# Four-phase graph network: two-layer graph convolutions around adjacency-biased multi-head attention

A Trainium2 kernel in raw Bass, and a series of changes to it. Each change is traced through the code, then its result is given.

The kernel runs four phases in turn: an undirected graph convolution, two attention phases and a directed graph convolution, each after the first reading the DRAM tensor that the phase before it stored. A phase walks 32 groups of 256 tokens as two streams of 16 rounds, and `run_stages` gives the engines one common interleaved order of stages. SP loads `xin` and `adjin` and stores `xout`; Pool, ScalarE, VectorE and TensorE share normalisation, softmax, transposes and matrix products, the products with the weights being formed from float32r high and low parts. Most buffers belong to a stream, and each stream has one counting semaphore per compute engine, so a wait such as `DV("shift", i)` names one instruction of one round. Loads and stores have semaphores of their own that rise by 16 per transfer.

## The inputs

The reference program's inputs, by name, type and shape:

~~~text
x: float32 [128, 64, 384]
adj: float32 [128, 64, 64]
L0_gnn_W_left: float32 [2, 384, 384]
L0_gnn_W_right: float32 [2, 384, 384]
L0_gnn_W_lin: float32 [2, 384, 384]
L0_gnn_b_lin: float32 [2, 384]
L0_gnn_ln_a: float32 [2, 384]
L0_gnn_ln_b: float32 [2, 384]
L1_gnn_Wq: float32 [384, 384]
L1_gnn_Wk: float32 [384, 384]
L1_gnn_Wv: float32 [384, 384]
L1_gnn_bv: float32 [384]
L1_gnn_Wo: float32 [384, 384]
L1_gnn_bo: float32 [384]
L2_gnn_Wq: float32 [384, 384]
L2_gnn_Wk: float32 [384, 384]
L2_gnn_Wv: float32 [384, 384]
L2_gnn_bv: float32 [384]
L2_gnn_Wo: float32 [384, 384]
L2_gnn_bo: float32 [384]
L3_gnn_Wl: float32 [2, 384, 384]
L3_gnn_bl: float32 [2, 384]
L3_gnn_Ws: float32 [2, 384, 384]
L3_gnn_bs: float32 [2, 384]
L3_gnn_Wr: float32 [2, 384, 384]
L3_gnn_br: float32 [2, 384]
L3_gnn_ln_w: float32 [2, 384]
L3_gnn_ln_b: float32 [2, 384]
~~~

## The kernel

This version passes the check below. Parts that the changes do not touch are left out, as marked.

~~~python
from contextlib import ExitStack
import numpy as np
import concourse.bass as bass
from concourse import mybir
GRAPHS, NODES, FEAT = 128, 64, 384
P = 128
C = FEAT // P
T = 2
TOK = T * P
STREAMS = 2
GROUPS = GRAPHS * NODES // TOK
ITER = GROUPS // STREAMS
HEADS = 12
HD = FEAT // HEADS
HT = HEADS * T
HPC = P // HD
BANK = 512
MATS = 6
LN_EPS = 1e-5
LAG_GCN0, LAG_ATT, LAG_GCN3 = 12, 7, 12
ALU = mybir.AluOpType
ACT = mybir.ActivationFunctionType
F32 = mybir.dt.float32
F32R = mybir.dt.float32r
AX = mybir.AxisListType
class Count:
    def __init__(self, names):
        self.names = names
        self.place = {name: k + 1 for k, name in enumerate(names)}
    def __call__(self, name, i):
        return i * len(self.names) + self.place[name]
    def all_before(self, i):
        return i * len(self.names)
def stage_order(stages, lag):
    n = len(stages)
    for j in range(n):
        yield stages[j], 0, False
        yield stages[(j - lag) % n], 1, j < lag
def run_stages(eng, order, todo):
    order = [(todo[stage], s, late) for stage, s, late in order if stage in todo]
    for stage, s, late in order:
        if not late:
            stage(s, 0)
    with eng.Fori(1, ITER) as i:
        for stage, s, late in order:
            stage(s, i - 1 if late else i)
    for stage, s, late in order:
        if late:
            stage(s, ITER - 1)
def head_tile(t, h):
    return (h % HPC) * T * C + t * C + h // HPC
def exact_product(nc, out, terms):
    for k, (lhs_hi, lhs_lo, rhs_hi, rhs_lo) in enumerate(terms):
        nc.tensor.matmul(out, lhs_hi, rhs_hi, start=(k == 0), stop=False)
        nc.tensor.matmul(out, lhs_hi, rhs_lo, start=False, stop=False)
        last = nc.tensor.matmul(out, lhs_lo, rhs_hi, start=False, stop=(k == len(terms) - 1))
    return last
class Shared:
    pass
def weight_split(nc, g, phase, n_mats, act, dve):
    if act is not None:
        act.wait_ge(g.weights_in[phase], 16)
        for m in range(n_mats):
            nc.scalar.activation(g.w_hi[:, m], g.w_raw[:, m], ACT.Copy).then_inc(g.hi_split[phase], 1)
    if dve is not None:
        dve.wait_ge(g.weights_in[phase], 16)
        for m in range(n_mats):
            dve.wait_ge(g.hi_split[phase], m + 1)
            nc.vector.tensor_tensor(g.w_lo[:, m], g.w_raw[:, m], g.w_hi[:, m].bitcast(F32),
                                    ALU.subtract).then_inc(g.lo_split[phase], 1)
def move_program(nc, sp, g, phase, n_mats, rows, x_in, x_out, adj_list, bufs, sems, x_free, adj_free, x_new):
    for dst, src in rows:
        sp.dma_start(dst, src.partition_broadcast(P)).then_inc(sems.params_in, 16)
    def load(s, i):
        group = i * STREAMS + s
        sp.dma_start(bufs[s].xin[:], x_in[group]).then_inc(sems.x_in[s], 16)
        for k, a in enumerate(adj_list):
            sp.dma_start(bufs[s].adjin[:, k], a[group]).then_inc(sems.adj_in[s], 16)
    def store(s, i):
        x_new(s, i)
        sp.dma_start(x_out[i * STREAMS + s], bufs[s].xout[:]).then_inc(sems.stored[s], 16)
    for s in range(STREAMS):
        load(s, 0)
    if phase + 1 < len(g.weights):
        sp.wait_ge(g.hi_split[phase], n_mats)
        sp.wait_ge(g.lo_split[phase], n_mats)
        nxt = g.weights[phase + 1]
        sp.dma_start(g.w_raw[:, :nxt.shape[1]], nxt).then_inc(g.weights_in[phase + 1], 16)
    with sp.Fori(1, ITER) as i:
        for s in range(STREAMS):
            x_free(s, i - 1)
            adj_free(s, i - 1)
            load(s, i)
        for s in range(STREAMS):
            store(s, i - 1)
    for s in range(STREAMS):
        store(s, ITER - 1)
    for s in range(STREAMS):
        sp.wait_ge(sems.stored[s], 16 * ITER)
class Sems:
    pass
class Buf:
    pass
def phase_sems(nc, ctx, phase):
    m = Sems()
    def sem(name):
        return ctx.enter_context(nc.semaphore(f"{name}_{phase}"))
    m.params_in = sem("params_in")
    m.start_zero = sem("start_zero")
    m.factor_set = sem("factor_set")
    m.x_in, m.adj_in, m.stored, m.pe_done, m.act_done, m.dve_done, m.pool_done = (
        [sem(f"{name}{s}") for s in range(STREAMS)]
        for name in ("x_in", "adj_in", "stored", "pe_done", "act_done", "dve_done", "pool_done"))
    return m
def attention_phase(nc, g, phase, bias_times, x_in, x_out, adj, bv, bo):
    SCALE = float(FEAT) ** -0.5
    WQ, WK, WV, WO = range(4)
# ... lines 118 to 120 left out
    PE = Count(["hT", "q", "k", "v", "scores", "pt0", "pt1", "pt2", "pt3", "pt4", "pt5", "pv", "out"])
    AC = Count(["h", "hT_hi", "q", "e", "pt0", "pt2", "pt4", "oT_hi"])
    DV = Count(["stats", "aggr", "var", "shift", "hT_lo", "k", "v", "s", "max", "absmax", "diff", "sum", "rsum",
                "factor", "p", "pt1", "pt3", "pt5", "oT_lo", "xout"])
    PO = Count(["bias", "xb", "rstd", "p"])
    with ExitStack() as ctx:
        def sb(name, shape, dt=F32):
            return ctx.enter_context(nc.sbuf_tensor(f"{name}_{phase}", shape, dt))
        sems = phase_sems(nc, ctx, phase)
        pe_done, act_done, dve_done, pool_done = sems.pe_done, sems.act_done, sems.dve_done, sems.pool_done
        bv_row = sb("bv_row", [P, FEAT])
        bo_row = sb("bo_row", [P, FEAT])
        bias_factor = sb("bias_factor", [P, T, NODES])
        bufs = []
        for s in range(STREAMS):
            b = Buf()
            b.xin = sb(f"xin{s}", [P, T, FEAT])
            b.adjin = sb(f"adjin{s}", [P, 1, T, NODES])
            b.xb = sb(f"xb{s}", [P, T, FEAT])
            b.bias = sb(f"bias{s}", [P, T, NODES])
# ... lines 141 to 167 left out
        @block.sync
        def _(sp):
            def x_free(s, i):
                sp.wait_ge(act_done[s], AC("h", i))
                sp.wait_ge(pool_done[s], PO("xb", i))
            def x_new(s, i):
                sp.wait_ge(dve_done[s], DV("xout", i))
            move_program(nc, sp, g, phase, 4, [(bv_row[:], bv), (bo_row[:], bo)], x_in, x_out, [adj], bufs,
                         sems, x_free, lambda s, i: None, x_new)
        @block.gpsimd
        def _(pool):
            pool.wait_ge(sems.params_in, 32)
            nc.gpsimd.memset(bias_factor[:], bias_times / SCALE).then_inc(sems.factor_set, 1)
            pool.wait_ge(sems.factor_set, 1)
            def norm(s, i):
                b = bufs[s]
                pool.wait_ge(dve_done[s], DV.all_before(i))
                pool.wait_ge(sems.adj_in[s], 16 * (i + 1))
                pool.wait_ge(sems.x_in[s], 16 * (i + 1))
                nc.gpsimd.tensor_tensor(b.bias[:], b.adjin[:, 0], bias_factor[:], ALU.mult)\
                    .then_inc(pool_done[s], 1)
                nc.gpsimd.tensor_tensor(b.xb[:], b.xin[:], bo_row[:].unsqueeze(1).broadcast_to([P, T, FEAT]),
                                        ALU.add).then_inc(pool_done[s], 1)
                pool.wait_ge(dve_done[s], DV("var", i))
                nc.gpsimd.tensor_tensor(b.rstd[:], b.rstd[:], g.neg_half[:, 0:T],
                                        ALU.pow).then_inc(pool_done[s], 1)
                pool.wait_ge(pool_done[s], PO("rstd", i))
            def soft_c(s, i):
                b = bufs[s]
                pool.wait_ge(dve_done[s], DV("factor", i))
                nc.gpsimd.tensor_tensor(b.p[NODES:P, :, NODES:P], b.s[NODES:P],
                                        b.factor[NODES:P].unsqueeze(2).broadcast_to([NODES, HT, NODES]),
                                        ALU.mult).then_inc(pool_done[s], 1)
                pool.wait_ge(pool_done[s], PO("p", i))
            run_stages(pool, order, {"norm": norm, "soft_c": soft_c})
        @block.scalar
        def _(act):
            weight_split(nc, g, phase, 4, act, None)
            def norm(s, i):
                b = bufs[s]
                act.wait_ge(dve_done[s], DV("shift", i))
                for t in range(T):
                    ins = nc.scalar.activation(b.h[:, t], b.xin[:, t], ACT.Relu, bias=b.shift[:, t:t + 1],
                                               scale=b.rstd[:, t:t + 1])
                ins.then_inc(act_done[s], 1)
            def hT(s, i):
                b = bufs[s]
                act.wait_ge(pe_done[s], PE("hT", i))
                nc.scalar.activation(b.t_hi[:], b.ps_row, ACT.Copy).then_inc(act_done[s], 1)
            def q(s, i):
                b = bufs[s]
                act.wait_ge(pe_done[s], PE("q", i))
                nc.scalar.activation(b.q[:], b.ps_row2, ACT.Copy).then_inc(act_done[s], 1)
            def soft_b(s, i):
                b = bufs[s]
                act.wait_ge(dve_done[s], DV("diff", i))
                nc.scalar.activation(b.s[:], b.s[:], ACT.Exp, scale=SCALE).then_inc(act_done[s], 1)
            def pt(u):
                def stage(s, i):
                    b = bufs[s]
                    act.wait_ge(pe_done[s], PE(f"pt{u}", i))
                    nc.scalar.activation(b.pT[:, 4 * u:4 * u + 4], b.ps[:, u % 4, :], ACT.Copy)\
                        .then_inc(act_done[s], 1)
                return stage
            def pv(s, i):
                b = bufs[s]
                act.wait_ge(pe_done[s], PE("pv", i))
                nc.scalar.activation(b.t_hi[:], b.ps_row2, ACT.Copy).then_inc(act_done[s], 1)
            run_stages(act, order, {"norm": norm, "hT": hT, "q": q, "soft_b": soft_b, "pt0": pt(0),
                                    "pt2": pt(2), "pt4": pt(4), "pv": pv})
        @block.vector
        def _(dve):
            weight_split(nc, g, phase, 4, None, dve)
            for s in range(STREAMS):
                nc.vector.memset(bufs[s].p[:], 0.0).then_inc(sems.start_zero, 1)
            dve.wait_ge(sems.params_in, 32)
            dve.wait_ge(sems.start_zero, STREAMS)
            def norm(s, i):
                b = bufs[s]
                dve.wait_ge(sems.x_in[s], 16 * (i + 1))
                for t in range(T):
                    ins = nc.vector.bn_stats(b.st[:, t], b.xin[:, t])
                ins.then_inc(dve_done[s], 1)
                dve.wait_ge(dve_done[s], DV("stats", i))
                nc.vector.memset(g.pad[:], 0.0)
                for t in range(T):
                    ins = nc.vector.bn_aggr(b.mv[:, t], b.st[:, t])
                ins.then_inc(dve_done[s], 1)
                dve.wait_ge(dve_done[s], DV("aggr", i))
                nc.vector.tensor_scalar(b.rstd[:], b.mv[:, :, 1], LN_EPS, None, ALU.add)\
                    .then_inc(dve_done[s], 1)
                dve.wait_ge(pool_done[s], PO("rstd", i))
                nc.vector.scalar_tensor_tensor(b.shift[:], b.mv[:, :, 0], -1.0, b.rstd[:], ALU.mult,
                                               ALU.mult).then_inc(dve_done[s], 1)
            def hT(s, i):
                b = bufs[s]
                dve.wait_ge(act_done[s], AC("hT_hi", i))
                nc.vector.tensor_tensor(b.t_lo[:], b.ps_row, b.t_hi[:].bitcast(F32), ALU.subtract)\
                    .then_inc(dve_done[s], 1)
            def k(s, i):
                b = bufs[s]
                dve.wait_ge(pe_done[s], PE("k", i))
                nc.vector.tensor_copy(b.k[:], b.ps_row).then_inc(dve_done[s], 1)
            def v(s, i):
                b = bufs[s]
                dve.wait_ge(pe_done[s], PE("v", i))
                nc.vector.tensor_tensor(b.v[:], b.ps[:, 2:4, 0:FEAT],
                                        bv_row[:].unsqueeze(1).broadcast_to([P, T, FEAT]),
                                        ALU.add).then_inc(dve_done[s], 1)
            def soft_a(s, i):
                b = bufs[s]
                dve.wait_ge(pe_done[s], PE("scores", i))
                dve.wait_ge(pool_done[s], PO("bias", i))
                for t in range(T):
                    ins = nc.vector.tensor_tensor(
                        b.s[:].rearrange("p (r t c) k -> p r t c k", r=HPC, t=T)[:, :, t], b.ps_s[:, :, t],
                        b.bias[:, t:t + 1].unsqueeze(1).broadcast_to([P, HPC, C, NODES]), ALU.add)
                ins.then_inc(dve_done[s], 1)
                dve.wait_ge(dve_done[s], DV("s", i))
                nc.vector.tensor_reduce(b.max[:], b.s[:], AX.X, ALU.max).then_inc(dve_done[s], 1)
# ... lines 288 to 294 left out
            def soft_c(s, i):
                b = bufs[s]
                dve.wait_ge(act_done[s], AC("e", i))
                nc.vector.tensor_reduce(b.sum[:], b.s[:], AX.X, ALU.add).then_inc(dve_done[s], 1)
                dve.wait_ge(dve_done[s], DV("sum", i))
                nc.vector.reciprocal(b.rsum[:], b.sum[:]).then_inc(dve_done[s], 1)
                dve.wait_ge(dve_done[s], DV("rsum", i))
                nc.vector.scalar_tensor_tensor(b.factor[:], b.absmax[:], 0.0, b.rsum[:], ALU.not_equal,
                                               ALU.mult).then_inc(dve_done[s], 1)
                dve.wait_ge(dve_done[s], DV("factor", i))
                nc.vector.tensor_tensor(b.p[0:NODES, :, 0:NODES], b.s[0:NODES],
                                        b.factor[0:NODES].unsqueeze(2).broadcast_to([NODES, HT, NODES]),
                                        ALU.mult).then_inc(dve_done[s], 1)
            def pt(u):
                def stage(s, i):
                    b = bufs[s]
                    dve.wait_ge(pe_done[s], PE(f"pt{u}", i))
                    nc.vector.tensor_copy(b.pT[:, 4 * u:4 * u + 4],
                                          b.ps[:, u % 4, :].rearrange("p (h k) -> p h k", k=P))\
                        .then_inc(dve_done[s], 1)
                return stage
            def pv(s, i):
                b = bufs[s]
                dve.wait_ge(act_done[s], AC("oT_hi", i))
                nc.vector.tensor_tensor(b.t_lo[:], b.ps_row2, b.t_hi[:].bitcast(F32), ALU.subtract)\
                    .then_inc(dve_done[s], 1)
            def out(s, i):
                b = bufs[s]
                dve.wait_ge(pe_done[s], PE("out", i))
                dve.wait_ge(pool_done[s], PO("xb", i))
                dve.wait_ge(sems.stored[s], 16 * i)
                nc.vector.tensor_tensor(b.xout[:], b.ps[:, 0:2, 0:FEAT], b.xb[:], ALU.add)\
                    .then_inc(dve_done[s], 1)
            run_stages(dve, order, {"norm": norm, "hT": hT, "k": k, "v": v, "soft_a": soft_a,
                                    "soft_b": soft_b, "soft_c": soft_c, "pt1": pt(1), "pt3": pt(3),
                                    "pt5": pt(5), "pv": pv, "out": out})
        @block.tensor
        def _(pe):
            pe.wait_ge(g.hi_split[phase], 4)
            pe.wait_ge(g.lo_split[phase], 4)
            pe.wait_ge(g.const_in, g.const_count)
            def hT(s, i):
                b = bufs[s]
                pe.wait_ge(act_done[s], AC("h", i))
                pe.wait_ge(dve_done[s], DV.all_before(i))
                for c in range(C):
# ... lines 341 to 344 left out
            def project_T(b, out, m):
                for o in range(C):
                    mm = exact_product(nc, out[:, o], [
                        (g.w_hi[:, m, c, o * P:(o + 1) * P], g.w_lo[:, m, c, o * P:(o + 1) * P],
                         b.t_hi[:, c], b.t_lo[:, c]) for c in range(C)])
                return mm
            def project(b, banks, m):
                for t in range(T):
                    mm = exact_product(nc, b.ps[:, banks + t, 0:FEAT], [
                        (b.t_hi[:, c, t * P:(t + 1) * P], b.t_lo[:, c, t * P:(t + 1) * P],
                         g.w_hi[:, m, c], g.w_lo[:, m, c]) for c in range(C)])
                return mm
            def q(s, i):
                pe.wait_ge(act_done[s], AC("hT_hi", i))
                pe.wait_ge(dve_done[s], DV("hT_lo", i))
                project_T(bufs[s], bufs[s].ps_row2, WQ).then_inc(pe_done[s], 1)
            def k(s, i):
                project_T(bufs[s], bufs[s].ps_row, WK).then_inc(pe_done[s], 1)
            def v(s, i):
                pe.wait_ge(act_done[s], AC("q", i))
                project(bufs[s], 2, WV).then_inc(pe_done[s], 1)
# ... lines 366 to 378 left out
            def pt(u):
                def stage(s, i):
                    b = bufs[s]
                    if u == 0:
                        pe.wait_ge(dve_done[s], DV("p", i))
                        pe.wait_ge(pool_done[s], PO("p", i))
                    if u >= 4:
                        if u % 2 == 0:
# ... lines 387 to 405 left out
            def out(s, i):
                pe.wait_ge(act_done[s], AC("oT_hi", i))
                pe.wait_ge(dve_done[s], DV("oT_lo", i))
                project(bufs[s], 0, WO).then_inc(pe_done[s], 1)
# ... lines 410 to 412 left out
def gcn_phase(nc, g, phase, directed, x_in, x_out, adjs, params):
    TEMPER = float(np.sqrt(FEAT))
# ... lines 415 to 419 left out
    def both(names):
        return [f"{name}_{l}" for l in range(2) for name in names]
    if directed:
        PE = Count(both(["hT", "u", "aT", "agg0", "agg1", "lin"]))
        AC = Count(["h"] + both(["hT", "e", "bd", "agg0_hi", "agg1_hi", "z", "h_next"])[:-1])
        DV = Count(["stats", "aggr", "var", "shift"] + both(
# ... lines 426 to 428 left out
        PO = Count(["adj", "x", "rstd"] + both(["lstd", "za"]))
        LN_LAST_EPS = 1e-12
    else:
        PE = Count(both(["hT", "ml", "mr", "u", "aT", "agg", "lin"]))
        AC = Count(["h"] + both(["hT_hi", "hT", "ml", "e", "agg_hi", "z", "h_next"])[:-1])
        DV = Count(["stats", "aggr", "var", "shift"] + both(
            ["hT_lo", "mr", "w", "u", "ea", "asum", "asum_eps", "rasum", "share", "att", "aT",
             "agg_lo", "ctx", "lstats", "laggr", "lvar", "lsig", "lrstd", "lshift", "zb"]) + ["xout"])
        PO = Count(["adj", "clr", "x", "rstd"] + both(["lstd", "za"]))
    with ExitStack() as ctx:
        def sb(name, shape, dt=F32):
            return ctx.enter_context(nc.sbuf_tensor(f"{name}_{phase}", shape, dt))
# ... lines 441 to 488 left out
        @block.sync
        def _(sp):
            def x_free(s, i):
                sp.wait_ge(act_done[s], AC("h", i))
                sp.wait_ge(pool_done[s], PO("x", i))
            def x_new(s, i):
                sp.wait_ge(dve_done[s], DV("xout", i))
            if phase == 0:
                sp.dma_start(g.w_raw[:, :g.weights[0].shape[1]], g.weights[0]).then_inc(g.weights_in[0], 16)
                for dst, src in g.const_loads:
                    sp.dma_start(dst, src).then_inc(g.const_in, 16)
            pairs = [(rows[l][k][:], params[l][k]) for l in range(2) for k in range(len(params[l]))]
            move_program(nc, sp, g, phase, 6, pairs, x_in, x_out, adjs, bufs, sems, x_free,
                         lambda s, i: None, x_new)
        n_rows = sum(len(p) for p in params)
        @block.gpsimd
        def _(pool):
            if phase == 0:
                nc.gpsimd.memset(g.neg_half[:], -0.5).then_inc(g.powers, 1)
                nc.gpsimd.memset(g.ones[:], 1.0).then_inc(g.powers, 1)
                nc.gpsimd.memset(g.pos_half[:], 0.5).then_inc(g.powers, 1)
            pool.wait_ge(g.powers, 3)
            pool.wait_ge(g.const_in, g.const_count)
            pool.wait_ge(sems.params_in, 16 * n_rows)
            def norm(s, i):
                b = bufs[s]
                pool.wait_ge(dve_done[s], DV.all_before(i))
                pool.wait_ge(sems.adj_in[s], 16 * n_adj * (i + 1))
                pool.wait_ge(sems.x_in[s], 16 * (i + 1))
                nc.gpsimd.tensor_tensor(b.adj[:], b.adjin[:, 0], g.ones[:], ALU.mult)\
                    .then_inc(pool_done[s], 1)
                if not directed:
                    for k in range(2):
                        ins = nc.gpsimd.tensor_tensor(b.clr[:, :, k], b.adjin[:, k],
                                                      g.tri[:, k:k + 1].broadcast_to([P, T, NODES]), ALU.mult)
                    ins.then_inc(pool_done[s], 1)
                nc.gpsimd.tensor_scalar(b.x[:], b.xin[:], 1.0, 0.0, ALU.mult, ALU.add)\
                    .then_inc(pool_done[s], 1)
                pool.wait_ge(dve_done[s], DV("var", i))
                nc.gpsimd.tensor_tensor(b.rstd[:], b.rstd[:], g.neg_half[:, 0:T],
                                        ALU.pow).then_inc(pool_done[s], 1)
            def ln(l):
                def stage(s, i):
                    b = bufs[s]
                    pool.wait_ge(dve_done[s], DV(f"lvar_{l}", i))
                    nc.gpsimd.tensor_tensor(b.rstd[:], b.rstd[:], (g.neg_half if directed else g.pos_half)[:, 0:T],
                                            ALU.pow).then_inc(pool_done[s], 1)
                    pool.wait_ge(act_done[s], AC(f"z_{l}", i))
                    nc.gpsimd.tensor_tensor(b.z[:], b.z[:], rows[l][-2][:].unsqueeze(1).broadcast_to([P, T, FEAT]),
                                            ALU.mult).then_inc(pool_done[s], 1)
                return stage
            run_stages(pool, order, {"norm": norm, "ln_0": ln(0), "ln_1": ln(1)})
        @block.scalar
        def _(act):
            weight_split(nc, g, phase, 6, act, None)
            def norm(s, i):
                b = bufs[s]
                act.wait_ge(dve_done[s], DV("shift", i))
                for t in range(T):
                    ins = nc.scalar.activation(b.h[:, t], b.xin[:, t], ACT.Relu, bias=b.shift[:, t:t + 1],
                                               scale=b.rstd[:, t:t + 1])
                ins.then_inc(act_done[s], 1)
            def layer(l):
                def hT(s, i):
                    b = bufs[s]
                    act.wait_ge(pe_done[s], PE(f"hT_{l}", i))
                    if not directed:
                        nc.scalar.activation(b.t_hi[:], b.ps_row, ACT.Copy).then_inc(act_done[s], 1)
                        act.wait_ge(dve_done[s], DV(f"hT_lo_{l}", i))
                    nc.scalar.activation(b.hT[:], b.ps_row, ACT.Copy).then_inc(act_done[s], 1)
                def ml(s, i):
                    b = bufs[s]
                    act.wait_ge(pe_done[s], PE(f"ml_{l}", i))
                    nc.scalar.activation(b.mlr[:, :, 0], b.ps_row2, ACT.Copy).then_inc(act_done[s], 1)
                def soft(s, i):
                    b = bufs[s]
                    act.wait_ge(dve_done[s], DV(f"diff_{l}" if directed else f"u_{l}", i))
                    nc.scalar.activation(b.e[:], b.e[:], ACT.Exp, scale=1.0 / TEMPER if directed else 1.0)\
                        .then_inc(act_done[s], 1)
                def att(s, i):
                    b = bufs[s]
                    act.wait_ge(dve_done[s], DV(f"att_{l}", i))
                    nc.scalar.activation(b.a_bd[0:NODES, :, 0:NODES], b.att[0:NODES], ACT.Copy)
                    nc.scalar.activation(b.a_bd[NODES:P, :, NODES:P], b.att[NODES:P], ACT.Copy)\
                        .then_inc(act_done[s], 1)
                def agg(s, i):
                    b = bufs[s]
                    act.wait_ge(pe_done[s], PE(f"agg_{l}", i))
                    nc.scalar.activation(b.t_hi[:], b.ps_row2, ACT.Copy).then_inc(act_done[s], 1)
                def agg_t(t):
                    def stage(s, i):
                        b = bufs[s]
                        act.wait_ge(pe_done[s], PE(f"agg{t}_{l}", i))
                        nc.scalar.activation(b.agg_hi[:, t], b.ps[:, 0:C, 0:3 * P], ACT.Copy)\
                            .then_inc(act_done[s], 1)
                    return stage
                def ln(s, i):
                    b = bufs[s]
                    act.wait_ge(dve_done[s], DV(f"lshift_{l}", i))
                    for t in range(T):
                        ins = nc.scalar.activation(b.z[:, t], b.ctx[:, t], ACT.Identity,
                                                   bias=b.shift[:, t:t + 1], scale=b.rstd[:, t:t + 1])
                    ins.then_inc(act_done[s], 1)
                    if l == 0:
                        act.wait_ge(dve_done[s], DV("zb_0", i))
                        nc.scalar.activation(b.h[:], b.z[:], ACT.Relu).then_inc(act_done[s], 1)
                if directed:
                    return {f"hT_{l}": hT, f"soft_{l}": soft, f"att_{l}": att, f"agg0_{l}": agg_t(0),
                            f"agg1_{l}": agg_t(1), f"ln_{l}": ln}
                return {f"hT_{l}": hT, f"ml_{l}": ml, f"soft_{l}": soft, f"agg_{l}": agg, f"ln_{l}": ln}
            run_stages(act, order, {"norm": norm, **layer(0), **layer(1)})
        @block.vector
        def _(dve):
            weight_split(nc, g, phase, 6, None, dve)
            for s in range(STREAMS):
                nc.vector.memset(bufs[s].a_bd[:], 0.0).then_inc(sems.start_zero, 1)
            dve.wait_ge(g.const_in, g.const_count)
            dve.wait_ge(sems.params_in, 16 * n_rows)
            dve.wait_ge(sems.start_zero, STREAMS)
            def wait_own(s, name, i):
                dve.wait_ge(dve_done[s], DV(name, i))
            def norm(s, i):
                b = bufs[s]
                dve.wait_ge(sems.x_in[s], 16 * (i + 1))
                for t in range(T):
                    ins = nc.vector.bn_stats(b.st[:, t], b.xin[:, t])
                ins.then_inc(dve_done[s], 1)
                wait_own(s, "stats", i)
                nc.vector.memset(g.pad[:], 0.0)
                for t in range(T):
                    ins = nc.vector.bn_aggr(b.mv[:, t], b.st[:, t])
                ins.then_inc(dve_done[s], 1)
                wait_own(s, "aggr", i)
                nc.vector.tensor_scalar(b.rstd[:], b.mv[:, :, 1], LN_EPS, None, ALU.add)\
                    .then_inc(dve_done[s], 1)
                dve.wait_ge(pool_done[s], PO("rstd", i))
                nc.vector.scalar_tensor_tensor(b.shift[:], b.mv[:, :, 0], -1.0, b.rstd[:], ALU.mult,
                                               ALU.mult).then_inc(dve_done[s], 1)
            def layer(l):
                def hT(s, i):
                    b = bufs[s]
                    dve.wait_ge(act_done[s], AC(f"hT_hi_{l}", i))
                    nc.vector.tensor_tensor(b.t_lo[:], b.ps_row, b.t_hi[:].bitcast(F32), ALU.subtract)\
                        .then_inc(dve_done[s], 1)
                def mr(s, i):
                    b = bufs[s]
                    dve.wait_ge(pe_done[s], PE(f"mr_{l}", i))
                    nc.vector.tensor_copy(b.mlr[:, :, 1], b.ps_row).then_inc(dve_done[s], 1)
                def normalise_start(s, i):
                    b = bufs[s]
                    wait_own(s, f"asum_{l}", i)
                    nc.vector.tensor_scalar(b.rasum[:], b.asum[:], 1e-10, None, ALU.add)\
                        .then_inc(dve_done[s], 1)
                    wait_own(s, f"asum_eps_{l}", i)
                    nc.vector.reciprocal(b.rasum[:], b.rasum[:]).then_inc(dve_done[s], 1)
                    wait_own(s, f"rasum_{l}", i)
                def soft(s, i):
                    b = bufs[s]
                    dve.wait_ge(pe_done[s], PE(f"u_{l}", i))
                    dve.wait_ge(pool_done[s], PO("x", i))
                    if directed:
                        scores = b.ps[:, 3, 0:T * NODES].rearrange("p (t j) -> p t j", t=T)
# ... lines 651 to 655 left out
                    else:
                        nc.vector.tensor_tensor(
                            b.w[:], b.ps[:, 2, 0:T * P].rearrange("p (t k j) -> p t k j", t=T, k=2),
                            b.clr[:], ALU.mult).then_inc(dve_done[s], 1)
                        wait_own(s, f"w_{l}", i)
                        nc.vector.tensor_tensor(b.e[:], b.w[:, :, 0], b.w[:, :, 1], ALU.add)\
                            .then_inc(dve_done[s], 1)
                def att(s, i):
                    b = bufs[s]
                    dve.wait_ge(act_done[s], AC(f"e_{l}", i))
                    if directed:
                        nc.vector.tensor_reduce(b.sum[:], b.e[:], AX.X, ALU.add).then_inc(dve_done[s], 1)
                        wait_own(s, f"sum_{l}", i)
                        nc.vector.reciprocal(b.rsum[:], b.sum[:]).then_inc(dve_done[s], 1)
                        nc.vector.tensor_tensor(b.e[:], b.e[:], b.adj[:], ALU.mult).then_inc(dve_done[s], 1)
                        wait_own(s, f"ea_{l}", i)
                        nc.vector.tensor_tensor(b.e[:], b.e[:],
                                                b.rsum[:].unsqueeze(2).broadcast_to([P, T, NODES]),
                                                ALU.mult).then_inc(dve_done[s], 1)
                        wait_own(s, f"a_{l}", i)
                    else:
                        nc.vector.tensor_tensor(b.e[:], b.e[:], b.adj[:], ALU.mult).then_inc(dve_done[s], 1)
                        wait_own(s, f"ea_{l}", i)
                    nc.vector.tensor_reduce(b.asum[:], b.e[:], AX.X, ALU.add).then_inc(dve_done[s], 1)
                    normalise_start(s, i)
                    if directed:
                        nc.vector.tensor_tensor(b.att[:], b.e[:],
                                                b.rasum[:].unsqueeze(2).broadcast_to([P, T, NODES]),
                                                ALU.mult).then_inc(dve_done[s], 1)
                        wait_own(s, f"att_{l}", i)
                        nc.vector.tensor_tensor(
                            b.parts[:], b.att[:].unsqueeze(2).broadcast_to([P, T, 3, NODES]),
                            g.part_rows[:].unsqueeze(1).broadcast_to([P, T, 3, NODES]),
                            ALU.mult).then_inc(dve_done[s], 1)
                        wait_own(s, f"parts_{l}", i)
                        nc.vector.tensor_reduce(b.psum[:], b.parts[:], AX.X, ALU.add)\
# ... lines 692 to 700 left out
                def aT(s, i):
# ... lines 702 to 704 left out
                    if directed:
                        nc.vector.tensor_tensor(
                            b.aT[:], got.unsqueeze(2).broadcast_to([P, T, 3, P]),
                            g.part_cols[:].unsqueeze(1).broadcast_to([P, T, 3, P]),
                            ALU.mult).then_inc(dve_done[s], 1)
                    else:
                        nc.vector.tensor_copy(b.aT[:], got).then_inc(dve_done[s], 1)
                def agg(s, i):
                    b = bufs[s]
                    dve.wait_ge(act_done[s], AC(f"agg_hi_{l}", i))
                    nc.vector.tensor_tensor(b.t_lo[:], b.ps_row2, b.t_hi[:].bitcast(F32), ALU.subtract)\
                        .then_inc(dve_done[s], 1)
# ... lines 717 to 724 left out
                def lin(s, i):
                    b = bufs[s]
                    dve.wait_ge(pe_done[s], PE(f"lin_{l}", i))
                    if directed:
                        for m in range(3):
                            for t in range(T):
                                ins = nc.vector.scalar_tensor_tensor(
                                    b.ctx[:, t], rows[l][m][:], b.psum[:, t, m:m + 1],
                                    b.ps[:, t, 0:FEAT] if m == 0 else b.ctx[:, t], ALU.mult, ALU.add)
                            ins.then_inc(dve_done[s], 1)
                            wait_own(s, f"c{m}_{l}", i)
                    else:
                        for t in range(T):
                            ins = nc.vector.scalar_tensor_tensor(
                                b.ctx[:, t], rows[l][0][:], b.share[:, t:t + 1], b.ps[:, t, 0:FEAT],
                                ALU.mult, ALU.add)
                        ins.then_inc(dve_done[s], 1)
                        wait_own(s, f"ctx_{l}", i)
# ... lines 743 to 745 left out
                    wait_own(s, f"lstats_{l}", i)
                    nc.vector.memset(g.pad[:], 0.0)
                    for t in range(T):
                        ins = nc.vector.bn_aggr(b.mv[:, t], b.st[:, t])
                    ins.then_inc(dve_done[s], 1)
                    wait_own(s, f"laggr_{l}", i)
                    if directed:
                        nc.vector.tensor_scalar(b.rstd[:], b.mv[:, :, 1], 1e-12, None, ALU.add)\
                            .then_inc(dve_done[s], 1)
                    else:
                        nc.vector.tensor_scalar(b.rstd[:], b.mv[:, :, 1], FEAT / (FEAT - 1.0), None, ALU.mult)\
                            .then_inc(dve_done[s], 1)
                def ln(s, i):
                    b = bufs[s]
                    dve.wait_ge(pool_done[s], PO(f"lstd_{l}", i))
                    if not directed:
                        nc.vector.tensor_scalar(b.rstd[:], b.rstd[:], 1e-3, None, ALU.add)\
                            .then_inc(dve_done[s], 1)
                        wait_own(s, f"lsig_{l}", i)
                        nc.vector.reciprocal(b.rstd[:], b.rstd[:]).then_inc(dve_done[s], 1)
                        wait_own(s, f"lrstd_{l}", i)
                    nc.vector.scalar_tensor_tensor(b.shift[:], b.mv[:, :, 0], -1.0, b.rstd[:], ALU.mult,
                                                   ALU.mult).then_inc(dve_done[s], 1)
                    dve.wait_ge(pool_done[s], PO(f"za_{l}", i))
                    nc.vector.tensor_tensor(b.z[:], b.z[:], rows[l][-1][:].unsqueeze(1).broadcast_to([P, T, FEAT]),
                                            ALU.add).then_inc(dve_done[s], 1)
                    if l == 1:
                        wait_own(s, "zb_1", i)
                        dve.wait_ge(sems.stored[s], 16 * i)
                        nc.vector.scalar_tensor_tensor(b.xout[:], b.z[:], 0.0, b.x[:], ALU.max, ALU.add)\
                            .then_inc(dve_done[s], 1)
                both = {f"soft_{l}": soft, f"att_{l}": att, f"aT_{l}": aT, f"lin_{l}": lin, f"ln_{l}": ln}
                if directed:
                    return {**both, f"agg0_{l}": agg_t(0), f"agg1_{l}": agg_t(1)}
                return {**both, f"hT_{l}": hT, f"mr_{l}": mr, f"agg_{l}": agg}
            run_stages(dve, order, {"norm": norm, **layer(0), **layer(1)})
        @block.tensor
        def _(pe):
            pe.wait_ge(g.hi_split[phase], 6)
            pe.wait_ge(g.lo_split[phase], 6)
            pe.wait_ge(g.const_in, g.const_count)
            def layer(l):
                def hT(s, i):
                    b = bufs[s]
# ... lines 790 to 795 left out
                def project_T(b, out, m):
                    for o in range(C):
                        mm = exact_product(nc, out[:, o], [
                            (g.w_hi[:, m, c, o * P:(o + 1) * P], g.w_lo[:, m, c, o * P:(o + 1) * P],
                             b.t_hi[:, c], b.t_lo[:, c]) for c in range(C)])
                    return mm
                def ml(s, i):
                    pe.wait_ge(dve_done[s], DV(f"hT_lo_{l}", i))
                    project_T(bufs[s], bufs[s].ps_row2, 3 * l).then_inc(pe_done[s], 1)
                def mr(s, i):
                    pe.wait_ge(act_done[s], AC(f"hT_{l}", i))
                    project_T(bufs[s], bufs[s].ps_row, 3 * l + 1).then_inc(pe_done[s], 1)
# ... lines 808 to 877 left out
def graph_stack(nc, x, adj, adj_t, w0, w1, w2, w3, rows0, rows1, rows2, rows3, ident, tri, part_rows,
                part_cols, out):
    with ExitStack() as ctx:
        def sb(name, shape, dt=F32):
            return ctx.enter_context(nc.sbuf_tensor(name, shape, dt))
        def sem(name):
            return ctx.enter_context(nc.semaphore(name))
        g = Shared()
        g.ident = sb("ident", [P, P])
        g.tri = sb("tri", [P, 2, NODES])
        g.part_rows = sb("part_rows", [P, 3, NODES])
        g.part_cols = sb("part_cols", [P, 3, P])
        g.neg_half = sb("neg_half", [P, T])
        g.pos_half = sb("pos_half", [P, T])
        g.ones = sb("ones", [P, T, NODES])
        g.pad = sb("pad", [P, 1])
        g.w_hi = sb("w_hi", [P, MATS, C, FEAT], F32R)
        g.w_lo = sb("w_lo", [P, MATS, C, FEAT], F32R)
        g.w_raw = sb("w_raw", [P, MATS, C, FEAT])
        g.ps = [ctx.enter_context(nc.psum_tensor(f"ps{s}", [P, 4, BANK], F32)) for s in range(STREAMS)]
        g.weights = [w.rearrange("m (c p) o -> p m c o", p=P) for w in (w0, w1, w2, w3)]
        g.weights_in = [sem(f"weights_in{k}") for k in range(4)]
        g.hi_split = [sem(f"hi_split{k}") for k in range(4)]
        g.lo_split = [sem(f"lo_split{k}") for k in range(4)]
        g.powers = sem("powers")
        g.const_in = sem("const_in")
        g.const_loads = [(g.ident[:], ident), (g.tri[:], tri), (g.part_rows[:], part_rows),
                         (g.part_cols[:], part_cols)]
        g.const_count = 16 * len(g.const_loads)
        def groups(a):
            return a.rearrange("b s f -> (b s) f").rearrange("(n t p) f -> n p t f", t=T, p=P)
        between = [nc.dram_tensor(f"x_after_{k}", (GRAPHS, NODES, FEAT), F32, kind="Internal").ap()
                   for k in range(3)]
        xs = [groups(a) for a in [x] + between + [out]]
        a_n, a_t = groups(adj), groups(adj_t)
        gcn_phase(nc, g, 0, False, xs[0], xs[1], [a_n, a_t], [[r[l] for r in rows0] for l in range(2)])
        attention_phase(nc, g, 1, 2, xs[1], xs[2], a_n, *rows1)
        attention_phase(nc, g, 2, 1, xs[2], xs[3], a_n, *rows2)
        gcn_phase(nc, g, 3, True, xs[3], xs[4], [a_n], [[r[l] for r in rows3] for l in range(2)])
def kernel(**inputs):
    import concourse.bacc as bacc
    from concourse.bass_utils import run_bass_kernel_spmd
    def f(name):
        return np.asarray(inputs[name])
    def transposed(names, layers=None):
        if layers is None:
            return np.ascontiguousarray(np.stack([f(n).T for n in names]))
        return np.ascontiguousarray(np.stack([f(n)[l].T for l in range(layers) for n in names]))
# ... lines 926 to 933 left out
    arrays = {
# ... lines 935 to 942 left out
        "tri": np.ascontiguousarray(np.tile(tri.transpose(1, 0, 2), (P // NODES, 1, 1))),
        "part_rows": np.ascontiguousarray(np.tile(part_rows.transpose(1, 0, 2), (P // NODES, 1, 1))),
# ... lines 945 to 952 left out
    at = {name: nc.dram_tensor(f"in_{name}", a.shape, mybir.dt.from_np(a.dtype), kind="ExternalInput").ap()
          for name, a in arrays.items()}
    out = nc.dram_tensor("out", (GRAPHS, NODES, FEAT), F32, kind="ExternalOutput").ap()
# ... lines 956 to 961 left out
~~~

## The check

Each version is built for the chip and then run in the instruction-level simulator with its race detector on. The run must end, and the outputs must be finite and agree with the reference within bounds. A version can fail by a data race (a PSUM bank conflict among them), a semaphore race, a deadlock, NaN or inf, wrong values, a read of memory that it has not written, or a refusal by the build. The simulator fills memory that was never written with NaN and refuses most reads of bytes that still belong to an earlier tile.

## Change 1, to the kernel above

~~~diff
--- before.py
+++ after.py
@@ -191,7 +191,6 @@
                 pool.wait_ge(dve_done[s], DV("var", i))
                 nc.gpsimd.tensor_tensor(b.rstd[:], b.rstd[:], g.neg_half[:, 0:T],
                                         ALU.pow).then_inc(pool_done[s], 1)
-                pool.wait_ge(pool_done[s], PO("rstd", i))
             def soft_c(s, i):
                 b = bufs[s]
                 pool.wait_ge(dve_done[s], DV("factor", i))
~~~

The change removes Pool's wait on its own PO("rstd", i) at the end of norm in attention_phase. Two things are to be checked: whether every reader and later writer of b.rstd is still ordered after the pow by another wait, and whether pool_done[s] can reach the values waited for under PO("rstd", i) and PO("p", i) only through the instructions those names stand for.

VectorE writes `b.rstd` as `var`, Pool raises it to a power in place, and VectorE reads it after `dve.wait_ge(pool_done[s], PO("rstd", i))`. ScalarE reads it after `DV("shift", i)`, hence later still. The next writer is VectorE's `var` of round `i + 1`; by then VectorE has passed the `rstd` wait and, in `hT`, `AC("hT_hi", i)`, which follows ScalarE's read.

Consecutive Pool instructions are no barrier between Q7 cores, as the Trainium skill's GPSIMD page says, so `soft_c`, which covers partitions 64 to 127 only, needs real proof that the full-width pow ended. Pool and VectorE run `norm` and `soft_c` in the same `order`. Any pow ahead of a `soft_c` was waited for by VectorE before it issued that `factor`, and Pool waits for `DV("factor", i)`.

`PO` has four names with one increment each. `bias`, `xb` and the pow make `4 * i + 3`; `p` cannot stand in, since it needs `factor`. The kept wait for `PO("p", i)`, `4 * i + 4`, holds back the next round's `bias`. Both counts are unambiguous.

Verdict: it passes the check.

Result: the version passed the check.

## Change 2, to the kernel above

~~~diff
--- before.py
+++ after.py
@@ -96,7 +96,7 @@
     for s in range(STREAMS):
         store(s, ITER - 1)
     for s in range(STREAMS):
-        sp.wait_ge(sems.stored[s], 16 * ITER)
+        sp.wait_ge(sems.stored[s], 16 * ITER + 1)
 class Sems:
     pass
 class Buf:
@@ -240,6 +240,7 @@
             weight_split(nc, g, phase, 4, None, dve)
             for s in range(STREAMS):
                 nc.vector.memset(bufs[s].p[:], 0.0).then_inc(sems.start_zero, 1)
+                nc.vector.memset(g.mark[:, s:s + 1], 0.0).then_inc(sems.stored[s], 1)
             dve.wait_ge(sems.params_in, 32)
             dve.wait_ge(sems.start_zero, STREAMS)
             def norm(s, i):
@@ -322,7 +323,7 @@
                 b = bufs[s]
                 dve.wait_ge(pe_done[s], PE("out", i))
                 dve.wait_ge(pool_done[s], PO("xb", i))
-                dve.wait_ge(sems.stored[s], 16 * i)
+                dve.wait_ge(sems.stored[s], 16 * i + 1)
                 nc.vector.tensor_tensor(b.xout[:], b.ps[:, 0:2, 0:FEAT], b.xb[:], ALU.add)\
                     .then_inc(dve_done[s], 1)
             run_stages(dve, order, {"norm": norm, "hT": hT, "k": k, "v": v, "soft_a": soft_a,
@@ -602,6 +603,7 @@
             weight_split(nc, g, phase, 6, None, dve)
             for s in range(STREAMS):
                 nc.vector.memset(bufs[s].a_bd[:], 0.0).then_inc(sems.start_zero, 1)
+                nc.vector.memset(g.mark[:, s:s + 1], 0.0).then_inc(sems.stored[s], 1)
             dve.wait_ge(g.const_in, g.const_count)
             dve.wait_ge(sems.params_in, 16 * n_rows)
             dve.wait_ge(sems.start_zero, STREAMS)
@@ -890,6 +892,7 @@
         g.neg_half = sb("neg_half", [P, T])
         g.pos_half = sb("pos_half", [P, T])
         g.ones = sb("ones", [P, T, NODES])
+        g.mark = sb("mark", [P, STREAMS])
         g.pad = sb("pad", [P, 1])
         g.w_hi = sb("w_hi", [P, MATS, C, FEAT], F32R)
         g.w_lo = sb("w_lo", [P, MATS, C, FEAT], F32R)
~~~

The change adds g.mark, whose memsets on VectorE raise sems.stored[s] by 1 in both phase kinds, and raises by 1 the waits in out and at the end of move_program. Two things are to be checked: whether the 16 * i wait in ln of gcn_phase implies that all earlier stores have finished reading b.xout, and whether each phase's sems.stored[s] reaches 16 * ITER + 1 only after every store.

In `gcn_phase` VectorE's start now adds 1 to `sems.stored[s]`, and every store adds 16, so the count after round 0's store is 17. `ln` keeps `dve.wait_ge(sems.stored[s], 16 * i)` and then writes `b.xout`. At `i = 1` it asks for 16.

The Trainium skill's DMA page says that each SDMA engine adds 1 when its own share has landed and that only the full increment shows all data moved; a 128-partition transfer uses 16 engines. The memset's 1 plus 15 engines make 16. The wait can pass while one engine is still reading `b.xout`, and VectorE overwrites it. Every later round repeats this, since `1 + 16 * (i - 1) + 15` equals `16 * i`. A chip could store bytes of the wrong round.

`ITER` is 16, so a phase's full count is 257, the value that `move_program` now asks for, and `out` asks for `16 * i + 1`; those hold. Phase 0's `ln` in round 1 comes before either, with a semaphore race.

Verdict: it fails with a semaphore race.

Result: the version failed with a semaphore race.

~~~text
SemaphoreRace: DVE (I-988) waits for semaphore $121 stored0_0 >= 16, which can be met part-way through SP (I-128) (incremented it to 17): on hardware the wait may pass before all of it has landed.
~~~

## Change 3, to the kernel above

~~~diff
--- before.py
+++ after.py
@@ -96,7 +96,7 @@
     for s in range(STREAMS):
         store(s, ITER - 1)
     for s in range(STREAMS):
-        sp.wait_ge(sems.stored[s], 16 * ITER)
+        sp.wait_ge(sems.stored[s], 16 * ITER + 1)
 class Sems:
     pass
 class Buf:
@@ -240,6 +240,7 @@
             weight_split(nc, g, phase, 4, None, dve)
             for s in range(STREAMS):
                 nc.vector.memset(bufs[s].p[:], 0.0).then_inc(sems.start_zero, 1)
+                nc.vector.memset(g.mark[:, s:s + 1], 0.0).then_inc(sems.stored[s], 1)
             dve.wait_ge(sems.params_in, 32)
             dve.wait_ge(sems.start_zero, STREAMS)
             def norm(s, i):
@@ -322,7 +323,7 @@
                 b = bufs[s]
                 dve.wait_ge(pe_done[s], PE("out", i))
                 dve.wait_ge(pool_done[s], PO("xb", i))
-                dve.wait_ge(sems.stored[s], 16 * i)
+                dve.wait_ge(sems.stored[s], 16 * i + 1)
                 nc.vector.tensor_tensor(b.xout[:], b.ps[:, 0:2, 0:FEAT], b.xb[:], ALU.add)\
                     .then_inc(dve_done[s], 1)
             run_stages(dve, order, {"norm": norm, "hT": hT, "k": k, "v": v, "soft_a": soft_a,
@@ -602,6 +603,7 @@
             weight_split(nc, g, phase, 6, None, dve)
             for s in range(STREAMS):
                 nc.vector.memset(bufs[s].a_bd[:], 0.0).then_inc(sems.start_zero, 1)
+                nc.vector.memset(g.mark[:, s:s + 1], 0.0).then_inc(sems.stored[s], 1)
             dve.wait_ge(g.const_in, g.const_count)
             dve.wait_ge(sems.params_in, 16 * n_rows)
             dve.wait_ge(sems.start_zero, STREAMS)
@@ -771,7 +773,7 @@
                                             ALU.add).then_inc(dve_done[s], 1)
                     if l == 1:
                         wait_own(s, "zb_1", i)
-                        dve.wait_ge(sems.stored[s], 16 * i)
+                        dve.wait_ge(sems.stored[s], 16 * i + 1)
                         nc.vector.scalar_tensor_tensor(b.xout[:], b.z[:], 0.0, b.x[:], ALU.max, ALU.add)\
                             .then_inc(dve_done[s], 1)
                 both = {f"soft_{l}": soft, f"att_{l}": att, f"aT_{l}": aT, f"lin_{l}": lin, f"ln_{l}": ln}
@@ -890,6 +892,7 @@
         g.neg_half = sb("neg_half", [P, T])
         g.pos_half = sb("pos_half", [P, T])
         g.ones = sb("ones", [P, T, NODES])
+        g.mark = sb("mark", [P, STREAMS])
         g.pad = sb("pad", [P, 1])
         g.w_hi = sb("w_hi", [P, MATS, C, FEAT], F32R)
         g.w_lo = sb("w_lo", [P, MATS, C, FEAT], F32R)
~~~

The change adds g.mark, whose memsets on VectorE raise sems.stored[s] by 1 per phase, and raises by 1 the waits in out, ln and at the end of move_program. Two things are to be checked: whether every wait on sems.stored[s] counts exactly the increments that precede it in its phase, and whether mixing a VectorE increment with the stores' increments leaves each waited value unambiguous.

`phase_sems` makes `stored` anew for each phase and stream. Per phase VectorE's memset adds 1 and 16 stores add 16 each, 257 in all. `store(s, i)` issues only after `x_new` sees `DV("xout", i)`, and in both `out` and `ln` the wait for `16 * i + 1` precedes that `xout`. At this wait the increments that can exist are the memset's 1 and those of stores 0 to `i - 1`: exactly `16 * i + 1`. SP's last wait, 257, is likewise the full total.

The Trainium skill's DMA page has each SDMA engine add 1 as its share lands. Since every waited value is the maximum then possible, one missing engine keeps the wait closed, and no partial store can satisfy it. At `i = 0` the wait for 1 is met by a memset already ahead on VectorE's own queue, so it closes no circle.

The streams' memsets write different columns of `g.mark`. The next phase rewrites a column after VectorE has passed that wait for 1, which only the earlier memset could supply. The writes are ordered.

Verdict: it passes the check.

Result: the version passed the check.
